# A change to a kernel

A Trainium2 kernel in raw Bass. Each change is traced through the code before it is run; then its result is given, and at the end why.

## The inputs

The reference program's inputs, by name, type and shape:

~~~text
x: float32 [4, 512, 512]
ctx_512: float32 [4, 512, 128]
L0_xattn_q_norm_w: float32 [512]
L0_xattn_k_norm_w: float32 [128]
L0_xattn_w_out: float32 [512, 512]
L0_ffn_W_router: float32 [512, 8]
L0_ffn_W_gate: float32 [512, 1376]
L0_ffn_W_up: float32 [512, 1376]
L0_ffn_W_down: float32 [1376, 512]
L0_ffn_sA_gate: float32 [512, 8]
L0_ffn_sB_gate: float32 [8, 1376]
L0_ffn_sA_up: float32 [512, 8]
L0_ffn_sB_up: float32 [8, 1376]
L0_ffn_sA_down: float32 [1376, 8]
L0_ffn_sB_down: float32 [8, 512]
L0_ffn_A_gate: float32 [8, 512, 8]
L0_ffn_B_gate: float32 [8, 8, 1376]
L0_ffn_A_up: float32 [8, 512, 8]
L0_ffn_B_up: float32 [8, 8, 1376]
L0_ffn_A_down: float32 [8, 1376, 8]
L0_ffn_B_down: float32 [8, 8, 512]
L0_ffn_expert_bias: float32 [8]
L1_xattn_W_k: float32 [128, 128]
L1_xattn_b_k: float32 [128]
L1_xattn_ln_gamma: float32 [512]
L1_xattn_ln_beta: float32 [512]
L1_ffn_router_w: float32 [64, 512]
L1_ffn_w_gate: float32 [64, 512, 192]
L1_ffn_w_up: float32 [64, 512, 192]
L1_ffn_w_down: float32 [64, 192, 512]
~~~

## The kernel

This version passes the check below. Parts that the changes do not touch are left out, as marked.

~~~python
import concourse.bass as bass
from concourse import mybir
F32 = mybir.dt.float32
F32R = mybir.dt.float32r
BF16 = mybir.dt.bfloat16
U32 = mybir.dt.uint32
ALU = mybir.AluOpType
ACT = mybir.ActivationFunctionType
AX = mybir.AxisListType.X
P = 128
B, T, C = 4, 512, 512
NT = T // P
KC = C // P
H, G = 16, 4
HPG = H // G
HD = C // H
CKV = G * HD
# ... lines 18 to 32 left out
E1, K1, F1, CAP = 64, 8, 192, 128
FR, CH = F1 - P, C // 2
EDOWN, EREST = KC * 2 * F1, KC * 2 * F1 + C
ECOLS = EREST + CH
NTOK = B * T
SB, GE = 8, 8
SA = CAP // SB
# ... lines 40 to 42 left out
FAR = 1024.0
# ... lines 44 to 47 left out
HROW = C + E1
ABSENT = -3.0e38
EPS_LN, EPS_RMS, EPS_SIM = 1e-5, 1e-5, 1e-6
class Chain:
    def __init__(self, engine, sem, per, base=0):
        self.engine, self.sem, self.per, self.base, self.n = engine, sem, per, base, 0
# ... lines 54 to 57 left out
    def post(self, instruction):
        self.n += 1
        instruction.then_inc(self.sem, 1)
        return self.n
    def need(self, n):
        self.engine.wait_ge(self.sem, self.base + n)
    def end(self):
        assert self.n == self.per, (self.sem, self.n, self.per)
def build(nc, x, ctx_in, w, out, hx, acc):
# ... lines 67 to 78 left out
    PS = nc.alloc_psum_tensor("PS", [P, 8 * 512], F32)
    def bank(i, a=0, b=512, parts=P):
        return PS[0:parts, i * 512 + a:i * 512 + b]
    projected = PS[:, 2 * 512:4 * 512].rearrange("p (t c) -> p t c", t=NT)[:, :, 0:PJ]
    ident = sb("ident", [P, P])
# ... lines 84 to 87 left out
    IDX = sb("IDX", [P, E1], U32)
    before = sb("before", [P, P], BF16)
    ones = sb("ones", [P, P], BF16)
    steps_of = sb("steps_of", [P, SA + SB])
    numbers = sb("numbers", [P, 3])
    same = sb("same", [P, GE])
    SLOTS = sb("SLOTS", [P, C])
    TAKEN = sb("TAKEN", [P, E1])
    AT = sb("AT", [P, NT, E1])
    MK = sb("MK", [P, NT, E1], BF16)
# ... lines 98 to 124 left out
    rw = sb("rw", [P, KC, E1])
    low_rows = sb("low_rows", [P, 1])
    X = sb("X", [P, NT, C])
# ... lines 128 to 132 left out
    KV = sb("KV", [P, NT, CKV])
    ST6 = sb("ST6", [P, NT, 6])
    MV = sb("MV", [P, NT, 2])
    sm = [sb(f"sm{i}", [P, NT]) for i in range(6)]
    COV = sb("COV", [P, P])
    one = sb("one", [P, 1])
    key_sum, key_shift = sb("key_sum", [P, 1]), sb("key_shift", [P, 1])
    XN = sb("XN", [P, NT, C])
# ... lines 141 to 148 left out
    XW, QA, QB = XN[:, 0, :], XN[:, 1, :], XN[:, 2, :]
# ... lines 150 to 157 left out
    SSUM = sb("SSUM", [P, NT * HPG])
# ... lines 159 to 166 left out
    XTF = sb("XTF", [P, KC, T])
    Y = XN
# ... lines 169 to 201 left out
    HN = sb("HN", [P, NT, HROW])
    SCR = sb("SCR", [P, 2 * NT * E1])
    SC, SR = (SCR[:, i * NT * E1:(i + 1) * NT * E1].rearrange("p (t e) -> p t e", t=NT) for i in range(2))
    OT1 = SCR
    t8 = sb("t8", [P, NT, 8])
    nmx = sb("nmx", [P, NT])
# ... lines 208 to 213 stand in the diff
    assert place["at"] <= low_base + 2048
    place["at"] = lg_base
    LOW01 = sb("LOW01", [P, E1, SB], BF16)
# ... lines 217 to 219 left out
    SPREAD = sb("SPREAD", [P, SB, P])
# ... lines 221 to 238 left out
    HIGH4 = [sb(f"HIGH4_{t}", [P, E1, SA], BF16) for t in range(NT)]
    LOW4 = [[sb(f"LOW4_{i}_{t}", [P, E1, SB], BF16) for t in range(NT)] for i in range(3)]
    OWN = sb("OWN", [P, SB, E1])
# ... lines 242 to 256 left out
    def row(g):
        return slice(g, g + 1) if isinstance(g, int) else bass.ds(g, 1)
    def rows(ap, n):
# ... lines 260 to 266 stand in the diff
             "xn_ready xT_ps xT_hi xT_lo pj_ps sig_ready lg_ready lx_ps lx_hi lx_lo wxT_ps wxT_sb "
             "wg_hi wg_lo wd_hi wd_lo gate_ps up_ps sil_ready hid_ready hh_ready hl_ready dn_ps ha_ps "
             "ld_ready ld_hi ld_lo ffn_ps x2_ready "
# ... lines 270 to 276 stand in the diff
    scattered = [sem("scattered_even"), sem("scattered_odd")]
    acc_zeroed, combined = sem("acc_zeroed"), sem("combined")
    lists_loaded, spread_loaded, idx_ready = sem("lists_loaded"), sem("spread_loaded"), sem("idx_ready")
    expert_loaded = [sem(f"expert_loaded{s}") for s in range(NW)]
    gathered = [sem(f"gathered{s}") for s in range(NX)]
    LISTS = [(before, w["before"]), (ones, w["ones"]), (steps_of, w["steps_of"]), (numbers, w["numbers"]),
             (same, w["same"])]
    tables_loaded, setup_loaded, setup_dve, setup_act, setup_pool = (sem(n) for n in (
# ... lines 285 to 287 left out
    CONSTANTS = [(wk, w["wk"]), (low_rows, w["low_rows"]),
                 (rw, w["rw"]), (wo_raw, w["wo"]), (ac_raw, w["acat"]), (bd_raw, w["bdown"])]
    SETUP_LOADED = 16 * (len(CONSTANTS) + 4)
# ... lines 291 to 296 left out
    def alone(engine, name):
        engine.sem_inc(S["alone_" + name], 1)
# ... lines 299 to 352 left out
        def bank(self, *unit):
            return self.banks[self.at[unit] % len(self.banks)]
# ... lines 355 to 389 left out
    with nc.Block() as block:
        @block.sync
        def _(sp):
# ... lines 393 to 420 left out
            def feed(b):
                last = b == B - 1
# ... lines 423 to 438 left out
                for f in range(2, NF):
# ... lines 440 to 444 left out
                    if last and f == NF - 1:
                        sp.wait_ge(S["tile_ps"], 1 + NT * (B - 1))
                        sp.dma_start(SPREAD[:, :, :], w["spread"]).then_inc(spread_loaded, 16)
                if last:
                    sp.wait_ge(S["ffn_ps"], 1 + NT * B)
# ... lines 450 to 452 left out
                sp.wait_ge(S["x3_ready"], 1 + NT * (b + 1))
                alone(sp, "sp")
                sp.dma_start(rows(out[span(b, T), :], NT), X[:, :, :]).then_inc(S["out_stored"], 16)
            def store_rows(b):
                sp.wait_ge(S["gates_ready"], 1 + b + 1)
                alone(sp, "sp")
                sp.dma_start(rows(hx[span(b, T), :], NT), HN[:, :, :]).then_inc(S["hx_stored"], 16)
            for b in range(B - 1):
# ... lines 461 to 467 stand in the diff
            alone(sp, "sp")
            sp.dma_start(rows(gate_cols, NT), HN[:, :, C:HROW]).then_inc(S["hx_stored"], 16)
            def reload(e, s, r):
                sp.wait_ge(M["y_ps"], 1 + e + 1 - NW)
                alone(sp, "sp")
                sp.wait_ge(expert_loaded[s], 16 * r)
                alone(sp, "sp")
# ... lines 475 to 477 left out
        def _(pool):
# ... lines 479 to 483 left out
            def front_power(fb, n):
                pool.wait_ge(S["f_in"], 1 + 2 * fb + n)
                part = slice(NT, 2 * NT) if n == 1 else slice(0, NT)
                ins = pool.tensor_tensor(finv[:, part], fvar[:, part], mhalf[:, part], ALU.pow)
                ins.then_inc(S["f_out"], 1)
            def front_q(fb, t, qab=(QA, QB)):
# ... lines 490 to 492 left out
                pool.tensor_tensor(QR[:, row(t), :], qab[0].unsqueeze(1), qab[1].unsqueeze(1), ALU.add).then_inc(S["q_ready"], 1)
# ... lines 494 to 537 left out
            def ffn(b):
                last = b == B - 1
# ... lines 540 to 555 left out
                pool.tensor_tensor(KVT[:, :], KVT[:, :], gam[:, :], ALU.mult).then_inc(S["gam_ready"], 1)
# ... lines 557 to 652 left out
        def _(act):
# ... lines 654 to 689 left out
            def attention(a, turns, b):
                tail = b is not None
                def turned(g, t, n0, nh=1):
                    turns.turn(act, "P", g, t, n0, nh)
                    src = bank(turns.bank("P", g, t, n0, nh), 0, nh * (t + 1) * P)
                    src = src.rearrange("p (n j q) -> p n j q", n=nh, q=P) if nh > 1 else src.rearrange(
                        "p (j q) -> p j q", q=P)
                    act.activation(prob_T(t, n0, nh), src, ACT.Copy).then_inc(S["ring_a"], 1)
# ... lines 698 to 704 left out
                def exp_y(t):
                    act.wait_ge(S["y_ready"], 1 + NT * b + t + 1)
                    act.activation(Y[:, t, :], Y[:, t, :], ACT.Exp, bias=nmx[:, t:t + 1],
                                   accum_out=ssum[:, t:t + 1]).then_inc(S["e_ready"], 1)
# ... lines 709 to 717 left out
                for g in range(G):
# ... lines 719 to 756 left out
                    if tail and g == 0:
                        turns.turn(act, "o1")
                        act.activation(OT1[:, :], bank(turns.bank("o1")), ACT.Copy,
                                       scale=float(C) ** -0.5).then_inc(S["ring_a"], 1)
# ... lines 761 to 770 left out
            def softmax_exp(b):
                act.wait_ge(S["lgt_max"], 1 + b + 1)
                act.activation(SC[:, :, :], SC[:, :, :], ACT.Exp).then_inc(S["lgt_exp"], 1)
            def keys_values(a):
# ... lines 775 to 777 left out
                act.activation(KVT[:, :], bank(0), ACT.Identity, bias=bk_col[:, 0:1],
                               accum_out=key_sum[:, :]).then_inc(S["kv_act"], 1)
# ... lines 780 to 786 left out
            def ffn(b):
# ... lines 788 to 793 left out
                def normed(t):
                    act.activation(XN[:, t, :], X[:, t, :], ACT.Identity, bias=sm[4][:, t:t + 1],
                                   scale=sm[1][:, t:t + 1]).then_inc(S["xn_ready"], 1)
                def turned(t):
                    act.wait_ge(S["xT_ps"], 1 + NT * b + t + 1)
                    act.activation(XTH[:, :, t * P:(t + 1) * P], bank(TURNED_BANK[t]).rearrange(
                        "p (k q) -> p k q", k=KC), ACT.Copy).then_inc(S["xT_hi"], 1)
                for half, (t0, t1) in enumerate(((0, 1), (2, 3))):
# ... lines 802 to 804 left out
                    if half == 1:
                        act.wait_ge(S["cov_ps"], 1 + b + 1)
                        act.activation(COV[:, :], bank(0, 0, P), ACT.Copy, scale=1.0 / T).then_inc(S["cov_sb"], 1)
# ... lines 808 to 812 left out
                act.activation(r8[0][:, :, :], projected[:, :, 0:E0], ACT.Exp, scale=-1.0).then_inc(S["sig_ready"], 1)
                def wd_hi(slot):
                    act.activation(WHI[slot][:, WD:WSPLIT], WRAW[slot][:, WD:WSPLIT], ACT.Copy).then_inc(S["wd_hi"], 1)
# ... lines 816 to 831 left out
                for h in range(2):
                    act.wait_ge(S["lx_ps"], 1 + 2 * b + h + 1)
                    act.activation(LX1[0:RE, h, :], bank(6 + h, parts=RE), ACT.Copy).then_inc(S["lx_hi"], 1)
                    act.activation(LX2[:, h, :], bank(6 + h, parts=LRS), ACT.Copy).then_inc(S["lx_hi"], 1)
                act.wait_ge(S["wxT_ps"], 1 + b + 1)
                act.activation(WXT[:, :], bank(3, parts=LR), ACT.Copy).then_inc(S["wxT_sb"], 1)
# ... lines 838 to 844 left out
                act.activation(LDH[:, :], LD[:, :], ACT.Copy).then_inc(S["ld_hi"], 1)
            def last_tail(b):
                for t in range(NT):
# ... lines 848 to 863 stand in the diff
            keys_values(0)
            for b in range(B - 1):
                ffn(b)
                first_group(b + 1)
                attention(b + 1, ring(b + 1), b)
# ... lines 869 to 881 stand in the diff
                act.activation(XGT[u][:, :, :], bank(u).rearrange("p (k q) -> p k q", k=KC),
                               ACT.Copy).then_inc(M["xgt_sb"], 1)
            def expert_silu(e, u):
# ... lines 885 to 887 left out
            def expert_out(e, s):
# ... lines 889 to 891 left out
                act.activation(YE[s % NY][:, :].rearrange("p (h c) -> p h c", h=2),
                               PS[:, 5 * 512:7 * 512].rearrange("p (h c) -> p h c", h=2)[:, :, 0:CH], ACT.Copy).then_inc(M["y_sb"], 1)
# ... lines 894 to 906 left out
        def _(dve):
# ... lines 908 to 910 left out
            def sig(instruction, name, value):
                instruction.then_inc(S[name], 1)
                dve.wait_ge(S[name], 1 + value)
            def front_norms(fb):
                fstep.base, fstep.n = front_base(fb) if fb else 0, 0
                dve.wait_ge(S["ctx_loaded"], 16 * (fb + 1))
                alone(dve, "dve")
                for i in range(2 * NT):
                    if i == NT:
                        dve.wait_ge(S["x_loaded"], 16 * (fb + 1))
# ... lines 921 to 940 left out
                sig(dve.tensor_scalar(fvar[:, 0:NT], fsquare[:, :], EPS_RMS, None, ALU.add), "f_in", 2 * fb + 2)
# ... lines 942 to 945 left out
            def front_q(fb, t, qab=(QA, QB)):
                sc, mn = fscale[:, t:t + 1], FMV[:, NT + t, 0:1]
                def turned(dst, a0, a1, table, b0, b1):
                    return dve.scalar_tensor_tensor(out=heads(dst, b0, b1), in0=heads(XW, a0, a1), scalar=sc,
                                                    in1=table[:, t, b0:b1].unsqueeze(1).broadcast_to([P, H, b1 - b0]),
                                                    op0=ALU.mult, op1=ALU.mult)
# ... lines 952 to 956 left out
            def front_k(fb):
                groups = lambda ap, a, z: ap.rearrange("p (t g d) -> p t g d", t=NT, d=HD)[:, :, :, a:z]
                per_row = XW.rearrange("p (t c) -> p t c", t=NT)
                def turned(dst, a0, a1, table, b0, b1):
                    return dve.tensor_tensor(groups(dst, b0, b1), groups(XW, a0, a1),
                                             table[:, :, b0:b1].unsqueeze(2).broadcast_to([P, NT, G, b1 - b0]), ALU.mult)
# ... lines 963 to 981 left out
                def turned(dst, a0, a1, table, b0, b1):
                    return dve.tensor_tensor(parts(dst, b0, b1), parts(raw, a0, a1), per_tile(table, b0, b1, n), ALU.mult)
# ... lines 984 to 1034 left out
            def inverse_root(b, n):
                dve.wait_ge(S["norm_out"], 1 + NORMS * b + n)
# ... lines 1037 to 1043 left out
            def normed(b, n, dst, ready, t0=0, t1=NT):
                inverse_root(b, n)
                for t in range(t0, t1):
                    dve.tensor_scalar(dst[:, t, 0:C], X[:, t, :], MV[:, t, 0:1], sm[1][:, t:t + 1],
                                      ALU.subtract, ALU.mult).then_inc(S[ready], 1)
# ... lines 1049 to 1051 left out
                dve.tensor_tensor(X[:, t, :], bank(4 + t), X[:, t, :], ALU.add).then_inc(S["x2_ready"], 1)
            def stats_x2(b, t):
                dve.wait_ge(S["x2_ready"], 1 + NT * b + ranks_order(b).index(t) + 1)
                return step.post(dve.bn_stats(ST6[:, t, :], X[:, t, :]))
            def weighted(src, name, value):
                sig(dve.tensor_tensor(Y[:, NT - 1, :], src, OT1[:, :], ALU.mult), name, value)
            def similarity_variances(b, src, done):
                inverse_root(b, 3)
                done(dve.tensor_tensor(sm[3][:, :], src, sm[5][:, :], ALU.mult))
                step(dve.tensor_tensor(sm[2][:, :], sm[3][:, :], sm[5][:, :], ALU.mult))
                sig(dve.tensor_scalar(sm[0][:, :], sm[2][:, :], 0.0, EPS_SIM, ALU.max, ALU.add), "norm_in", NORMS * b + 4)
# ... lines 1063 to 1065 left out
            def similar(t, src):
                return dve.scalar_tensor_tensor(out=Y[:, t, :], in0=src, scalar=sm[4][:, t:t + 1], in1=bet[:, :],
                                                op0=ALU.mult, op1=ALU.add)
            def peak_y(t):
                dve.tensor_reduce(nmx[:, t:t + 1], Y[:, t, :], AX, ALU.max, negate=True).then_inc(S["y_ready"], 1)
            def divide_y(b, t0, t1):
                dve.wait_ge(S["e_ready"], 1 + NT * b + t1)
                step(dve.reciprocal(sm[2][:, t0:t1], ssum[:, t0:t1]))
            def x3(t):
                dve.scalar_tensor_tensor(out=X[:, t, :], in0=Y[:, t, :], scalar=sm[2][:, t:t + 1],
                                         in1=X[:, t, :], op0=ALU.mult, op1=ALU.add).then_inc(S["x3_ready"], 1)
            def stats_x3(b, t):
                dve.wait_ge(S["x3_ready"], 1 + NT * b + t + 1)
                return step.post(dve.bn_stats(ST6[:, t, :], X[:, t, :]))
            def attention(a, turns, b):
# ... lines 1081 to 1093 left out
                def turned(g, t, n0, nh=1):
                    turns.turn(dve, "P", g, t, n0, nh)
                    src = bank(turns.bank("P", g, t, n0, nh), 0, nh * (t + 1) * P)
                    src = src.rearrange("p (n j q) -> p n j q", n=nh, q=P) if t == 1 else src.rearrange(
                        "p (j q) -> p j q", q=P)
                    dve.tensor_copy(prob_T(t, n0, nh), src).then_inc(S["ring_d"], 1)
# ... lines 1100 to 1123 left out
                def y(t):
                    similar(t, of_ring("sim", t)).then_inc(S["ring_d"], 1)
                def peak(t):
                    turns.out(dve, "sim", t)
                    peak_y(t)
# ... lines 1129 to 1139 left out
                for g in range(G):
# ... lines 1141 to 1201 left out
                    if norm:
                        dve.wait_ge(S["hx_stored"], 16 * (b + 1))
# ... lines 1204 to 1213 left out
                    if sims:
                        y(2)
                        peak(2)
                    if soft:
                        divide_y(b, 2, 4)
                        x3(2)
# ... lines 1220 to 1225 stand in the diff
            def gates_begin(b, logits):
                step(dve.tensor_reduce(sm[2][:, :], logits, AX, ALU.max))
                sig(dve.tensor_tensor(SC[:, :, :], logits, sm[2][:, :].unsqueeze(2).broadcast_to([P, NT, E1]),
                                      ALU.subtract), "lgt_max", b + 1)
            def gates_rest(b):
                dve.wait_ge(S["lgt_exp"], 1 + b + 1)
                step(dve.tensor_reduce(sm[2][:, :], SC[:, :, :], AX, ALU.add))
# ... lines 1233 to 1243 left out
                sig(dve.tensor_scalar(MK[:, :, :], SR[:, :, :], 0.0, None, ALU.is_lt), "mk_ready", b + 1)
# ... lines 1245 to 1255 left out
            def positions(b, bk):
# ... lines 1257 to 1266 left out
            def high(t, dst):
                return dve.tensor_tensor(dst[:, :, :], AT[:, t, :].bitcast(U32).unsqueeze(2).broadcast_to([P, E1, SA]),
                                         steps_of[:, 0:SA].unsqueeze(1).broadcast_to([P, E1, SA]), ALU.is_equal)
            def low_01(t, dst):
                return dve.tensor_tensor(dst[:, :, :], SC[:, t, :].bitcast(U32).unsqueeze(2).broadcast_to([P, E1, SB]),
                                            steps_of[:, SA:SA + SB].unsqueeze(1).broadcast_to([P, E1, SB]), ALU.is_equal)
# ... lines 1273 to 1280 left out
            def list_step(b, f):
                if f == LIST_PAIRS[0] - 1:
                    dve.wait_ge(lists_loaded, 16 * len(LISTS))
                    positions(b, 3)
                if f - 2 in LIST_PAIRS:
                    fold(b, LIST_PAIRS.index(f - 2))
                if f + 1 in LIST_PAIRS:
                    q = LIST_PAIRS.index(f + 1)
                    for t in (2 * q, 2 * q + 1):
                        high(t, HIGH[t % 2]).then_inc(S["high_ready"], 1)
# ... lines 1291 to 1310 stand in the diff
                sig(dve.scalar_tensor_tensor(out=sm[4][:, t0:t1], in0=MV[:, t0:t1, 0], scalar=-1.0, in1=sm[1][:, t0:t1],
                                             op0=ALU.mult, op1=ALU.mult), "shift_ready", 2 * a + n)
            def after_attention(a):
                def x1(t):
                    dve.wait_ge(S["op_ps"], 1 + NT * a + t + 1)
                    dve.tensor_tensor(X[:, t, :], bank(2 + t), XIN[:, t, :], ALU.add).then_inc(S["x1_ready"], 1)
# ... lines 1317 to 1319 left out
                dve.wait_ge(S["out_stored"], 16 * (a + 1))
# ... lines 1321 to 1333 left out
            def ffn(b):
                last = b == B - 1
# ... lines 1336 to 1442 left out
                sig(dve.tensor_tensor(LD[:, :], bank(2, parts=LR), WXT[:, :], ALU.mult), "ld_ready", b + 1)
                dve.wait_ge(S["ld_hi"], 1 + b + 1)
                sig(dve.tensor_tensor(LDL[:, :], LD[:, :], LDH[:, :], ALU.subtract), "ld_lo", b + 1)
# ... lines 1446 to 1485 stand in the diff
            for b in range(B - 1):
                ffn(b)
                attention(b + 1, ring(b + 1), b)
                after_attention(b + 1)
            ffn(B - 1)
            last_tail(B - 1)
# ... lines 1492 to 1517 left out
        def _(pe):
# ... lines 1519 to 1537 left out
            def ranks_out(b, t):
                sl = slice(t * P, (t + 1) * P)
                three(bank(4 + t), (LDH[:, sl], LDL[:, sl]), (bdH[:, :], bdL[:, :]), False, True,
                      skip_group_check=True).then_inc(S["ffn_ps"], 1)
            def keep_clock(bk, n):
                for _ in range(n):
                    pe.matmul(bank(bk).rearrange("p (r k) -> p r k", k=P), identb[:, :],
                              mask_qk[:, :].unsqueeze(1).broadcast_to([P, NT, P]), start=True, stop=True)
# ... lines 1546 to 1574 left out
            def attention(a, turns, b):
# ... lines 1576 to 1582 left out
                def turn(g, t, n0, nh=1):
                    first = {3: 0, 2: 4, 1: 8, 0: 12}[t]
# ... lines 1585 to 1617 left out
                def normed_T(t):
# ... lines 1619 to 1626 left out
                    mm.then_inc(S["xT4_ps"], 1)
# ... lines 1628 to 1634 left out
                def similarity(t):
                    pe.wait_ge(S["gam_ready"], 1 + b + 1)
                    turns.free(pe, "sim", t)
                    pe.matmul(bank(turns.bank("sim", t)), OT1[:, t * P:(t + 1) * P], KVT[:, :], start=True,
                              stop=True).then_inc(S["ring_ps"], 1)
                def spread():
                    turns.out(pe, "o1")
                    pe.wait_ge(S["cov_sb"], 1 + b + 1)
# ... lines 1643 to 1653 left out
                def row_T(t):
                    pe.wait_ge(S["x2_ready"], 1 + NT * b + RANKS.index(t) + 1)
                    turns.free(pe, "xT3", t)
                    bk = turns.bank("xT3", t)
                    for k in range(KC):
                        mm = pe.transpose(bank(bk, k * P, (k + 1) * P), X[:, t, k * P:(k + 1) * P], ident[:, :])
                    mm.then_inc(S["ring_ps"], 1)
                def logits():
                    pe.wait_ge(S["xT4_sb"], 1 + NT * (b + 1))
                    for t in range(NT):
                        for k in range(KC):
# ... lines 1665 to 1670 stand in the diff
                    mm.then_inc(S["ctxT_ps"], 1)
                for g in range(G):
                    scores_next(g, 2)
                    if tail and g == 0:
                        pe.wait_ge(S["x2_ready"], 1 + NT * b + 3)
# ... lines 1676 to 1718 left out
                        scores_next(g + 1, 1)
                    if tail and g == 1:
                        similarity(2)
                    if tail and g == 0:
# ... lines 1723 to 1728 stand in the diff
                def projected_out(t, k0, k1):
                    sl = slice(t * P, (t + 1) * P)
                    for k in range(k0, k1):
                        mm = three(bank(2 + t), (OTH[:, k, sl], OTL[:, k, sl]), (woH[:, k, :], woL[:, k, :]),
# ... lines 1733 to 1735 left out
                if a == 0:
                    pe.wait_ge(setup_pool, 3)
                    pe.wait_ge(setup_loaded, SETUP_LOADED)
# ... lines 1739 to 1758 left out
            def positions(b, bk):
                pe.wait_ge(S["mk_ready"], 1 + b + 1)
# ... lines 1761 to 1769 left out
            def one_hots(bk, high, low, first, last):
                for e in range(0, E1, GE):
                    mm = pe.matmul(bank(bk, e * SB, (e + GE) * SB), high[:, e:e + GE, :].rearrange("p e a -> p (e a)"),
                                   low[:, e:e + GE, :].rearrange("p e c -> p (e c)"),
                                   start=(first and e == 0), stop=last,
                                   skip_group_check=True)
                return mm
            def list_step(b, f):
# ... lines 1778 to 1781 left out
                if f in LIST_PAIRS:
# ... lines 1783 to 1787 left out
                    for t in (2 * q, 2 * q + 1):
                        pe.wait_ge(S["high_ready"], 1 + NT * b + t + 1)
                        pe.wait_ge(S["low_ready"], 1 + NT * b + t + 1)
# ... lines 1791 to 1811 stand in the diff
                def turned(t):
                    pe.wait_ge(S["xn_ready"], 1 + NT * b + t + 1)
                    for k in range(KC):
                        mm = pe.transpose(bank(TURNED_BANK[t], k * P, (k + 1) * P), XN[:, t, k * P:(k + 1) * P],
                                          ident[:, :])
                    mm.then_inc(S["xT_ps"], 1)
# ... lines 1818 to 1830 left out
                mm.then_inc(S["cov_ps"], 1)
# ... lines 1832 to 1861 left out
                def down_first():
# ... lines 1863 to 1868 left out
                    def ranks_down(h, *w):
                        for part in w:
                            pe.matmul(bank(2, parts=LR), part[:, WAD:WAD + LR], h[:, :], start=False, stop=False,
                                      skip_group_check=True)
# ... lines 1873 to 1933 left out
                three(bank(2, parts=LR), (hi[:, WAD:WAD + LR], lo[:, WAD:WAD + LR]), (HH[slot][:, :], HL[slot][:, :]),
                      False, True, skip_group_check=True).then_inc(S["ha_ps"], 1)
                for t in range(NT):
                    sl = slice(t * P, (t + 1) * P)
                    mm = three(bank(4 + t), (HH[slot][:, sl], HL[slot][:, sl]),
                               (hi[:, WD:WD + C], lo[:, WD:WD + C]), False, False, skip_group_check=True)
                mm.then_inc(S["dn_ps"], 1)
            def last_tail(b):
                pe.wait_ge(S["ld_lo"], 1 + b + 1)
# ... lines 1943 to 1983 stand in the diff
            first_group(0)
            attention(0, ring(0), None)
            for b in range(B - 1):
# ... lines 1987 to 2014 left out
            def expert_out(e, s, r):
# ... lines 2016 to 2020 left out
                for h in range(2):
                    half = slice(h * FR, (h + 1) * FR)
# ... lines 2023 to 2028 left out
            def expert(e, s, r):
                last = isinstance(e, int) and e == E1 - 1
# ... lines 2031 to 2040 left out
def shape_constants():
# ... lines 2042 to 2062 left out
    scale = float(HD) ** -0.5
# ... lines 2064 to 2122 left out
~~~

## The check

Each version is built for the chip and then run in the instruction-level simulator with its race detector on. The run must end, and the outputs must be finite and agree with the reference within bounds. A version can fail by a data race, a semaphore race, a deadlock, NaN or inf, wrong values, a read of memory that it has not written, or a refusal by the build. The simulator fills memory that was never written with NaN and refuses most reads of bytes that still belong to an earlier tile.

## Change 1, to the kernel above

~~~diff
--- before.py
+++ after.py
@@ -208,6 +208,8 @@
     ssum = sb("ssum", [P, NT])
     low_base = place["at"]
     RDB = sb("RDB", [P, NT * HPG, HD])
+    UR = RDB[:, 0:2 * NT, :].rearrange("p (t a) d -> p t (a d)", t=NT)
+    TOP_E = RDB[:, 2 * NT:2 * NT + 1, :].rearrange("p a (t e) -> p t (a e)", t=NT)
     IDX1 = [sb(f"IDX1_{s}", [P, 1], U32) for s in range(NX)]
     place["at"] = low_base
     LOW = [sb(f"LOW{i}", [P, E1, SB], BF16) for i in range(2)]
@@ -260,7 +262,7 @@
         return ap.rearrange("(t p) c -> p t c", p=P)
     def bcast(ap, n):
         return ap.rearrange("(a n) -> a n", a=1).broadcast_to([P, n])
-    names = ("x_loaded ctx_loaded f_in f_out f_dve alone_dve alone_pool alone_pe alone_sp "
+    names = ("x_loaded ctx_loaded f_in f_out f_dve alone_dve alone_pool alone_sp "
              "qab_ready q_ready k_ready norm_in norm_out ctxT_ps ctxT_sb kvT_ps kv_ps kv_act kv_row "
              "stack_ready stack_T stack_sb_a s_ps s_max p_ready ring_ps ring_a ring_d pv_ps out_sb sums_inv o_ready "
              "oT_hi oT_lo oT_last_hi oT_last_lo op_ps x1_ready "
@@ -270,7 +272,7 @@
              "qv_ready xT3_ps xT3_sb o1_ps o1_sb sim_ps y_ready e_ready x3_ready "
              "xn4_ready xT4_ps xT4_sb lgt_ps lgt_max lgt_exp mk_ready pos_ps pos_taken high_ready low_ready tile_ps "
              "pair_out low_01 own_ready list_ps "
-             "shift_ready cov_ps cov_sb gam_ready gates_ready hx_stored out_stored dve_step  g_dve g_pool").split()
+             "rw_sum shift_ready cov_ps cov_sb gam_ready gates_ready hx_stored out_stored dve_step  g_dve g_pool").split()
     S = {n: sem(n) for n in names}
     w_loaded = [sem("w_loaded0"), sem("w_loaded1")]
     M = {n: sem("m_" + n) for n in ("idx xgt_ps xgt_sb gu_ps sil wc hm_twice hm hmt_ps hmt_sb y_ps y_sb added".split())}
@@ -461,7 +463,7 @@
                 feed(b)
             feed(B - 1)
             hidden_rows, gate_cols = hx[NTOK - T:NTOK, 0:C], hx[NTOK - T:NTOK, C:HROW]
-            sp.wait_ge(S["xn4_ready"], 1 + NT * B)
+            sp.wait_ge(S["xn_ready"], 1 + NT * (B + 1))
             alone(sp, "sp")
             sp.dma_start(rows(hidden_rows, NT), HN[:, :, 0:C]).then_inc(S["hx_stored"], 16)
             sp.wait_ge(S["gates_ready"], 1 + B)
@@ -848,16 +850,48 @@
                     act.wait_ge(S["xT3_ps"], 1 + t + 1)
                     act.activation(XTF[:, :, t * P:(t + 1) * P], bank(t).rearrange("p (k q) -> p k q", k=KC),
                                    ACT.Copy).then_inc(S["xT3_sb"], 1)
-                act.wait_ge(S["o1_ps"], 1 + 1)
-                act.activation(OT1[:, :], bank(4), ACT.Copy, scale=float(C) ** -0.5).then_inc(S["o1_sb"], 1)
-                for t in range(NT):
+                for half in range(2):
+                    act.wait_ge(S["o1_ps"], 1 + half + 1)
+                    act.activation(OT1[:, half * 2 * P:(half + 1) * 2 * P], bank(4 + half, 0, 2 * P), ACT.Copy,
+                                   scale=float(C) ** -0.5).then_inc(S["o1_sb"], 1)
+                def exp_y(t):
                     act.wait_ge(S["y_ready"], 1 + NT * b + t + 1)
                     act.activation(Y[:, t, :], Y[:, t, :], ACT.Exp, bias=nmx[:, t:t + 1],
                                    accum_out=ssum[:, t:t + 1]).then_inc(S["e_ready"], 1)
+                def turned(t):
+                    act.wait_ge(S["xT4_ps"], 1 + NT * b + t + 1)
+                    act.activation(XTF[:, :, t * P:(t + 1) * P], bank(t).rearrange("p (k q) -> p k q", k=KC),
+                                   ACT.Copy).then_inc(S["xT4_sb"], 1)
+                exp_y(0)
+                exp_y(1)
+                turned(0)
+                exp_y(2)
+                turned(1)
+                exp_y(3)
+                turned(2)
+                turned(3)
+            def last_rows(b):
+                def low_tile(t):
+                    act.wait_ge(S["low_01"], 1 + t + 1)
+                    act.activation(LOW4[1][t][:, :, :], LOW4[0][t][:, :, :], ACT.Copy,
+                                   scale=numbers[:, 1:2]).then_inc(S["low_ready"], 1)
+                    act.activation(LOW4[2][t][:, :, :], LOW4[0][t][:, :, :], ACT.Copy,
+                                   scale=float(NTOK - T + t * P)).then_inc(S["low_ready"], 1)
+                act.wait_ge(S["hx_stored"], 16 * (b + 1))
+                act.wait_ge(S["shift_ready"], 1 + 2 * B + 2)
                 for t in range(NT):
-                    act.wait_ge(S["xT4_ps"], 1 + NT * b + t + 1)
-                    act.activation(XTF[:, :, t * P:(t + 1) * P], bank(4 + t).rearrange("p (k q) -> p k q", k=KC),
-                                   ACT.Copy).then_inc(S["xT4_sb"], 1)
+                    act.activation(HN[:, t, 0:C], X[:, t, :], ACT.Identity, bias=sm[4][:, t:t + 1],
+                                   scale=sm[1][:, t:t + 1]).then_inc(S["xn_ready"], 1)
+                low_tile(0)
+                for t in range(NT):
+                    act.activation(UR[:, t, :], bank(4 + t, 0, E1), ACT.Exp, bias=nmx[:, t:t + 1],
+                                   scale=sm[1][:, t:t + 1], accum_out=ssum[:, t:t + 1]).then_inc(S["lgt_exp"], 1)
+                low_tile(1)
+                for t in range(NT):
+                    act.activation(TOP_E[:, t, :], t8[:, t, :], ACT.Exp, bias=nmx[:, t:t + 1],
+                                   scale=sm[1][:, t:t + 1]).then_inc(S["lgt_exp"], 1)
+                low_tile(2)
+                low_tile(3)
             first_stacks()
             first_group(0)
             attention(0, ring(0), None)
@@ -869,13 +903,7 @@
                 keys_values(b + 1)
             ffn(B - 1)
             last_tail(B - 1)
-            softmax_exp(B - 1)
-            for t in range(NT):
-                act.wait_ge(S["low_01"], 1 + t + 1)
-                act.activation(LOW4[1][t][:, :, :], LOW4[0][t][:, :, :], ACT.Copy,
-                               scale=numbers[:, 1:2]).then_inc(S["low_ready"], 1)
-                act.activation(LOW4[2][t][:, :, :], LOW4[0][t][:, :, :], ACT.Copy,
-                               scale=float(NTOK - T + t * P)).then_inc(S["low_ready"], 1)
+            last_rows(B - 1)
             def gathered_T(e, u):
                 act.wait_ge(M["xgt_ps"], 1 + e + 1)
                 act.wait_ge(M["gu_ps"], 1 + e - 1 if not isinstance(e, int) or e > 1 else 1)
@@ -1220,6 +1248,10 @@
                         x3(3)
                         n = stats_x3(b, 0)
                 normalise(G - 1)
+                if not tail:
+                    dve.wait_ge(S["rw_sum"], 1 + 1)
+                    step(dve.scalar_tensor_tensor(out=rw[:, :, :], in0=bank(1, 0, E1).unsqueeze(1).broadcast_to([P, KC, E1]),
+                                                  scalar=-1.0 / C, in1=rw[:, :, :], op0=ALU.mult, op1=ALU.add))
                 dve.wait_ge(S["oT_last_hi"], 1 + a + 1)
                 sig(dve.tensor_tensor(OTL[:, G - 1, :], OT[:, (G - 1) % 2, :], OTH[:, G - 1, :], ALU.subtract),
                     "oT_last_lo", a + 1)
@@ -1291,20 +1323,15 @@
                         step(low_01(t, LOW01))
                         sig(dve.tensor_scalar(LOW[t % 2][:, :, :], LOW01[:, :, :], numbers[:, 1 + t % 2:2 + t % 2], None,
                                               ALU.mult), "low_ready", NT * b + t + 1)
-            def last_list():
-                b = B - 1
-                positions(b, 6)
-                for t in range(NT):
-                    low_01(t, LOW4[0][t]).then_inc(S["low_01"], 1)
-                    high(t, HIGH4[t]).then_inc(S["high_ready"], 1)
+            def last_slots():
                 dve.wait_ge(S["tile_ps"], 1 + NT * B)
-                parts = bank(7).rearrange("p (g e c) -> p g e c", g=E1 // GE, c=SB)
+                parts = bank(0).rearrange("p (g e c) -> p g e c", g=E1 // GE, c=SB)
                 sig(dve.tensor_tensor(OWN[:, :, :].rearrange("p c (g e) -> p g e c", e=GE), parts,
                                       same[:, :].unsqueeze(1).unsqueeze(3).broadcast_to([P, E1 // GE, GE, SB]),
                                       ALU.mult), "own_ready", 1)
                 dve.wait_ge(S["list_ps"], 1 + 1)
-                step(dve.tensor_scalar(TAKEN[:, :], bank(5, 0, E1), 0.0, numbers[:, 0:1], ALU.is_equal, ALU.mult))
-                dve.scalar_tensor_tensor(out=IDX[:, :], in0=bank(5, 0, E1), scalar=-1.0, in1=TAKEN[:, :], op0=ALU.add,
+                step(dve.tensor_scalar(TAKEN[:, :], bank(2, 0, E1), 0.0, numbers[:, 0:1], ALU.is_equal, ALU.mult))
+                dve.scalar_tensor_tensor(out=IDX[:, :], in0=bank(2, 0, E1), scalar=-1.0, in1=TAKEN[:, :], op0=ALU.add,
                                          op1=ALU.add).then_inc(idx_ready, 1)
             def shifts(a, n, t0, t1):
                 inverse_root(a, n)
@@ -1446,40 +1473,84 @@
             def last_tail(b):
                 for t in range(NT):
                     x2(b, t)
-                    if t > 0:
-                        stats_x2(b, t - 1)
-                step.need(stats_x2(b, NT - 1))
+                for t in range(NT):
+                    n = stats_x2(b, t)
+                step.need(n)
                 aggregate()
                 variances(b, 3, EPS_LN)
                 dve.wait_ge(S["sim_ps"], 1 + 1)
-                weighted(bank(5), "qv_ready", 1)
-                dve.wait_ge(S["sim_ps"], 1 + 4)
-                similarity_variances(b, bank(6, 0, NT), step)
+                weighted(bank(6), "qv_ready", 1)
+                dve.wait_ge(S["sim_ps"], 1 + 3)
+                similarity_variances(b, bank(7, 0, NT), step)
                 similarity_scales(b)
-                made = [0] * NT
-                for t in range(NT + 1):
-                    if t < NT:
-                        dve.wait_ge(S["sim_ps"], 1 + (2, 3, 5, 6)[t])
-                        made[t] = step.post(similar(t, bank(t)))
-                    if t > 0:
-                        step.need(made[t - 1])
-                        peak_y(t - 1)
-                divide_y(b, 0, NT - 1)
-                for t in range(NT - 1):
-                    x3(t)
-                    n = stats_x3(b, t)
-                divide_y(b, NT - 1, NT)
-                x3(NT - 1)
-                n = stats_x3(b, NT - 1)
-                step.need(n)
+                def y(t):
+                    dve.wait_ge(S["sim_ps"], 1 + (2, 4, 5, 6)[t])
+                    return step.post(similar(t, bank(t)))
+                def peak(t, made):
+                    step.need(made)
+                    peak_y(t)
+                def router_row(t):
+                    return bank(4 + t, 0, E1)
+                def top(t):
+                    dve.wait_ge(S["lgt_ps"], 1 + b + t + 1)
+                    alone(dve, "dve")
+                    return step.post(dve.max(t8[:, t, :], router_row(t)))
+                def chosen(t, n):
+                    step.need(n)
+                    alone(dve, "dve")
+                    return step.post(dve.match_replace(SR[:, t, :], t8[:, t, :], router_row(t), ABSENT))
+                first = y(0)
+                second = y(1)
+                peak(0, first)
+                third = y(2)
+                peak(1, second)
+                divide_y(b, 0, 1)
+                x3(0)
+                fourth = y(3)
+                peak(2, third)
+                divide_y(b, 1, 2)
+                x3(1)
+                peak(3, fourth)
+                divide_y(b, 2, 3)
+                x3(2)
+                stats_x3(b, 0)
+                divide_y(b, 3, 4)
+                x3(3)
+                stats_x3(b, 1)
+                n = top(0)
+                stats_x3(b, 2)
+                chosen(0, n)
+                n = top(1)
+                last = stats_x3(b, 3)
+                chosen(1, n)
+                step.need(last)
                 aggregate()
                 variances(b, 5, EPS_LN)
+                chosen(2, top(2))
+                step.need(chosen(3, top(3)))
+                sig(dve.tensor_scalar(MK[:, :, :], SR[:, :, :], 0.5 * ABSENT, None, ALU.is_lt), "mk_ready", b + 1)
+                inverse_root(b, 5)
+                dve.scalar_tensor_tensor(out=sm[4][:, :], in0=MV[:, :, 0], scalar=-1.0, in1=sm[1][:, :], op0=ALU.mult,
+                                         op1=ALU.mult).then_inc(S["shift_ready"], 1)
+                dve.scalar_tensor_tensor(out=nmx[:, :], in0=t8[:, :, 0], scalar=-1.0, in1=sm[1][:, :], op0=ALU.mult,
+                                         op1=ALU.mult).then_inc(S["shift_ready"], 1)
+                step(dve.tensor_scalar(AT[:, :, :], SR[:, :, :], 0.5 * ABSENT, FAR, ALU.is_ge, ALU.mult))
+                step(dve.tensor_tensor(AT[:, :, :], AT[:, :, :], TAKEN[:, :].unsqueeze(1).broadcast_to([P, NT, E1]),
+                                       ALU.add))
+                positions(b, 1)
+                for t in range(NT):
+                    low_01(t, LOW4[0][t]).then_inc(S["low_01"], 1)
+                    high(t, HIGH4[t]).then_inc(S["high_ready"], 1)
+                dve.wait_ge(S["lgt_exp"], 1 + b + 2 * NT)
+                step(dve.tensor_reduce(sm[2][:, :], TOP_E, AX, ALU.add))
+                step(dve.scalar_tensor_tensor(out=sm[3][:, :], in0=ssum[:, :], scalar=1e-20, in1=sm[2][:, :], op0=ALU.mult,
+                                              op1=ALU.add))
+                step(dve.reciprocal(sm[2][:, :], sm[3][:, :]))
+                step(dve.tensor_tensor(UR, UR, MK[:, :, :], ALU.mult))
                 dve.wait_ge(S["hx_stored"], 16 * (b + 1))
-                normed(b, 5, HN, "xn4_ready")
-                dve.wait_ge(S["lgt_ps"], 1 + b + 1)
-                gates_begin(b, bank(4, 0, NT * E1).rearrange("p (t e) -> p t e", t=NT))
-                gates_rest(b)
-                last_list()
+                sig(dve.tensor_tensor(HN[:, :, C:HROW], UR, sm[2][:, :].unsqueeze(2).broadcast_to([P, NT, E1]), ALU.mult),
+                    "gates_ready", b + 1)
+                last_slots()
             attention(0, ring(0), None)
             assert fstep.n == KSTEPS["f_dve"] + KSTEPS["f_more"], fstep.n
             after_attention(0)
@@ -1665,6 +1736,13 @@
                             mm = pe.matmul(bank(1, t * E1, (t + 1) * E1), XTF[:, k, t * P:(t + 1) * P], rw[:, k, :],
                                            start=(k == 0), stop=(k == KC - 1))
                     mm.then_inc(S["lgt_ps"], 1)
+                def router_sums():
+                    pe.wait_ge(setup_loaded, SETUP_LOADED)
+                    pe.wait_ge(setup_dve, 4)
+                    for k in range(KC):
+                        mm = pe.matmul(bank(1, 0, E1), one[:, :].broadcast_to([P, P]), rw[:, k, :], start=(k == 0),
+                                       stop=(k == KC - 1))
+                    mm.then_inc(S["rw_sum"], 1)
                 def context_T():
                     for t in range(NT):
                         mm = pe.transpose(bank(0, t * P, (t + 1) * P), CTX[:, t, :], ident[:, :])
@@ -1723,6 +1801,8 @@
                         pe.wait_ge(S["x2_ready"], 1 + NT * (b + 1))
                     if g == G - 1:
                         context_T()
+                        if not tail:
+                            router_sums()
                     times_v(g)
                     if tail and g == 0:
                         keys_out()
@@ -1791,21 +1871,20 @@
                         one_hots(3, HIGH[t % 2], LOW[t % 2], t % 2 == 0, t % 2 == 1).then_inc(S["tile_ps"], 1)
             def last_list():
                 b = B - 1
-                keep_clock(0, 16)
                 pe.wait_ge(S["pair_out"], 1 + 2 * b)
-                pe.matmul(bank(7), ident[:, :], SLOTS[:, :], start=True, stop=False, skip_group_check=True)
-                positions(b, 6)
-                keep_clock(0, 18)
+                pe.matmul(bank(0), ident[:, :], SLOTS[:, :], start=True, stop=False, skip_group_check=True)
+                positions(b, 1)
+                keep_clock(3, 18)
                 for t in range(NT):
                     pe.wait_ge(S["high_ready"], 1 + NT * b + t + 1)
                     for i in range(2):
                         pe.wait_ge(S["low_ready"], 1 + NT * b + 2 * t + i + 1)
-                        mm = one_hots(7, HIGH4[t], LOW4[1 + i][t], False, i == 1 and t == NT - 1)
+                        mm = one_hots(0, HIGH4[t], LOW4[1 + i][t], False, i == 1 and t == NT - 1)
                     mm.then_inc(S["tile_ps"], 1)
                 pe.wait_ge(spread_loaded, 16)
                 pe.wait_ge(S["own_ready"], 1 + 1)
                 for c in range(SB):
-                    mm = pe.matmul(bank(5, 0, E1), SPREAD[:, c, :], OWN[:, c, :], start=(c == 0), stop=(c == SB - 1))
+                    mm = pe.matmul(bank(2, 0, E1), SPREAD[:, c, :], OWN[:, c, :], start=(c == 0), stop=(c == SB - 1))
                 mm.then_inc(S["list_ps"], 1)
                 keep_clock(3, 22)
             def ffn(b):
@@ -1943,41 +2022,47 @@
                 for t in range(NT):
                     ranks_out(b, t)
                 pe.wait_ge(S["pair_out"], 1 + 2 * b)
-                for t in range(NT):
-                    pe.wait_ge(S["x2_ready"], 1 + NT * b + t + 1)
+                def row_T(t, ready, name):
+                    pe.wait_ge(S[ready], 1 + NT * b + t + 1)
                     for k in range(KC):
                         mm = pe.transpose(bank(t, k * P, (k + 1) * P), X[:, t, k * P:(k + 1) * P], ident[:, :])
-                    mm.then_inc(S["xT3_ps"], 1)
-                pe.wait_ge(S["xT3_sb"], 1 + NT)
-                for k in range(KC):
-                    mm = pe.matmul(bank(4), KV[:, k, :], XTF[:, k, :], start=(k == 0), stop=(k == KC - 1))
-                mm.then_inc(S["o1_ps"], 1)
+                    mm.then_inc(S[name], 1)
+                for t in range(NT):
+                    row_T(t, "x2_ready", "xT3_ps")
+                for half in range(2):
+                    pe.wait_ge(S["xT3_sb"], 1 + 2 * half + 2)
+                    for k in range(KC):
+                        mm = pe.matmul(bank(4 + half, 0, 2 * P), KV[:, k, :], XTF[:, k, half * 2 * P:(half + 1) * 2 * P],
+                                       start=(k == 0), stop=(k == KC - 1))
+                    mm.then_inc(S["o1_ps"], 1)
                 pe.wait_ge(S["gam_ready"], 1 + B)
-                pe.wait_ge(S["o1_sb"], 1 + 1)
-                pe.matmul(bank(5), COV[:, :], OT1[:, :], start=True, stop=True).then_inc(S["sim_ps"], 1)
+                pe.wait_ge(S["o1_sb"], 1 + 2)
+                pe.matmul(bank(6), COV[:, :], OT1[:, :], start=True, stop=True).then_inc(S["sim_ps"], 1)
                 def similarity(t):
                     pe.matmul(bank(t), OT1[:, t * P:(t + 1) * P], KVT[:, :], start=True,
                               stop=True).then_inc(S["sim_ps"], 1)
+                def logits(t):
+                    pe.wait_ge(S["xT4_sb"], 1 + NT * b + t + 1)
+                    for k in range(KC):
+                        mm = pe.matmul(bank(4 + t, 0, E1), XTF[:, k, t * P:(t + 1) * P], rw[:, k, :],
+                                       start=(k == 0), stop=(k == KC - 1))
+                    mm.then_inc(S["lgt_ps"], 1)
                 similarity(0)
-                similarity(1)
                 pe.wait_ge(S["qv_ready"], 1 + 1)
                 for t in range(NT):
-                    mm = pe.matmul(bank(6, t, t + 1), Y[:, NT - 1, t * P:(t + 1) * P], one[:, :], start=True, stop=True)
+                    mm = pe.matmul(bank(7, t, t + 1), Y[:, NT - 1, t * P:(t + 1) * P], one[:, :], start=True, stop=True)
                 mm.then_inc(S["sim_ps"], 1)
-                similarity(2)
-                similarity(3)
-                keep_clock(7, 54)
-                for t in range(NT):
-                    pe.wait_ge(S["xn4_ready"], 1 + NT * b + t + 1)
-                    for k in range(KC):
-                        mm = pe.transpose(bank(4 + t, k * P, (k + 1) * P), HN[:, t, k * P:(k + 1) * P], ident[:, :])
-                    mm.then_inc(S["xT4_ps"], 1)
-                for t in range(NT):
-                    pe.wait_ge(S["xT4_sb"], 1 + NT * b + t + 1)
-                    for k in range(KC):
-                        mm = pe.matmul(bank(4, t * E1, (t + 1) * E1), XTF[:, k, t * P:(t + 1) * P], rw[:, k, :],
-                                       start=(k == 0), stop=(k == KC - 1))
-                mm.then_inc(S["lgt_ps"], 1)
+                for t in range(1, NT):
+                    similarity(t)
+                keep_clock(6, 14)
+                row_T(0, "x3_ready", "xT4_ps")
+                logits(0)
+                row_T(1, "x3_ready", "xT4_ps")
+                logits(1)
+                row_T(2, "x3_ready", "xT4_ps")
+                logits(2)
+                row_T(3, "x3_ready", "xT4_ps")
+                logits(3)
                 last_list()
             pe.wait_ge(tables_loaded, TABLES_LOADED)
             keep_clock(7, 10)
~~~

### Trace

1. The hunks in order:
   - Aliases `UR` and `TOP_E` over `RDB`.
   - `names`: `alone_pe` out, `rw_sum` in.
   - sp: the hidden-row store waits on `xn_ready` instead of `xn4_ready`.
   - ACT `last_tail`: OT1 in two halves from banks 4 and 5; `exp_y` and `turned` interleaved; XTF filled from banks 0-3.
   - ACT `last_rows` (new): HN, UR, TOP_E, LOW4; it replaces `softmax_exp` and the old loop.
   - DVE `attention`: when `not tail`, `rw` is rewritten from bank 1.
   - DVE `last_slots`: banks 0 and 2 for 7 and 5.
   - DVE `last_tail`: new order, top-8 from raw logits, gates at the end.
   - PE: `router_sums` into bank 1; its call at `g == G - 1`; `last_list` on banks 0, 1, 2; `last_tail` on new banks.

2. Aliases. `RDB` holds 16 x 32 = 512 floats, 2048 bytes. `UR` takes 8 x 32 = 256 floats, split as t=4, a=2, d=32, so each row has 64 = E1. `TOP_E` takes the next 32 floats as 4 x 8; the merged `a` has size 1, so the elements stay contiguous. LOW0 and LOW1 (1024 bytes each) lie on the same bytes. ACT writes UR only after `shift_ready`, which DVE posts after the earlier lists; PE waits `pair_out` before its first `row_T`. UR is written under its own name before DVE reads it. No space is added.

3. Algebra. `rw` becomes rw minus its column mean (`scalar=-1.0 / C`, bank 1 holding column sums on every partition through the ones operand). Then X·rw' equals (X - mean)·rw, and the scale `sm[1]` supplies the inverse deviation. Earlier batches feed rows of zero mean, so they are unchanged. Ranking is unaffected by a positive scale. The gate is e_i / (sum of top e + 1e-20 * sum e), which is p_i / (sum of top p + 1e-20) with p = e / sum e, the usual normalised form.

4. `router_sums`: who fills its operands? PE waits `setup_loaded` at its full total and `setup_dve` 4. DVE waits `rw_sum` 1 + 1 before rewriting `rw`, so read precedes write, and `step` orders the rewrite before `oT_last_lo`. The operand `one[:, :].broadcast_to([P, P])` is a zero-step stationary read; the DVE operand has one PSUM input and one SBUF input, which is legal. Is bank 1 free at `g == G - 1` of attention 0? The ring's banks are left out. `logits` in the tail also uses bank 1 inside attention, and `context_T` uses bank 0 next to it. This place stays unproved, as does the total of `setup_dve`.

5. PE tail, first half. `ranks_out` writes banks 4-7, DVE's `x2` reads them, and `row_T(t, "x2_ready", ...)` waits for each t, so by t=3 all of banks 4-7 are read. Half 0 writes bank 4 after `xT3_sb` 1 + 2, half 1 bank 5 after 1 + 4. ACT reads bank 4 while PE writes bank 5, so no shared bank. COV goes to bank 6 after `o1_sb` 1 + 2.

6. `sim_ps` counts: 1 for bank 6, 2 for similarity(0), 3 for bank 7, then 4, 5, 6. DVE waits 1 and 3, and `y` waits (2, 4, 5, 6): each fits. `similar(3)` overwrites Y's last row, which PE read for count 3; count 6 covers that.

7. Can the interleaving deadlock? DVE: y0, y1, peak0, y2, peak1, divide 0, x3(0), y3, peak2, divide 1, x3(1), peak3, divide 2. ACT: exp 0, exp 1, `turned(0)`, which needs x3(0); that needs only exp 0. exp 2 needs peak2, which precedes divide 2. `turned(1)` needs x3(1) and logits(0) on PE, both free. exp 3 then feeds divide 3. `top(0)` comes after x3(3), and PE logits(0) waited only for `turned(0)`. The chain ends without a cycle.

8. Banks in that part. `row_T(0, "x3_ready", ...)` rewrites bank 0 after x3(0), which follows y(0)'s read; likewise for 1, 2, 3. `keep_clock(6, 14)` follows `qv_ready`, so `weighted` has read bank 6. logits(3) writes bank 7 after x3(3), beyond `similarity_variances`. `top(t)` waits `1 + b + t + 1`: three earlier increments plus t + 1, right for b = 3. DVE reads bank 4 while PE writes 5.

9. SR lies in OT1's second half. `chosen` writes SR after `sim_ps` 6, when PE has read all of OT1. `chosen` waits for its `top`, and MK waits for the last `chosen`. The threshold 0.5 * ABSENT separates replaced logits from real ones.

10. `last_rows` waits. `hx_stored` 16*(b+1) = 64: `attention` waits 16*(b+1) with b = 0 before any batch's rows are stored, so the count must stand at 16 ahead of the batch stores, and three stores give 64. `shift_ready`: two per attention, 2B, plus sm[4] and nmx, so 2B + 2 is met by both. ACT then reads X, sm[1], sm[4], nmx, t8, all complete. Bank 4+t is read by ACT only after every DVE read of it.

11. `xn_ready`: 4 x 4 = 16 from ffn plus 4 gives 20 = NT*(B+1), matching sp. The hidden store can raise `hx_stored` before DVE's own wait for 64. ACT saw 64 before posting `xn_ready`, so the third store had landed and that wait cannot be met by partial counts. HN columns 0:C and C:HROW are disjoint.

12. `lgt_exp`: b earlier, then 8; DVE waits `1 + b + 2 * NT`, which covers UR and TOP_E. ACT's `low_tile` waits need `low_01`, issued by DVE before that wait, so no cycle. `ssum` was consumed by `divide_y` before ACT rewrites it.

13. `last_list`: bank 0 takes SLOTS with start=True after `turned(0)`; bank 1 takes positions after `turned(1)`; `keep_clock(3, 18)` follows `xT4_sb` for tile 3. `low_ready` reaches NT*b + 8 on both sides, and the last one also shows ACT past its reads of banks 4-7 before the experts. `own_ready` covers bank 0; bank 2 was read by `turned(2)`.

14. Same-engine DVE chains: sm[2], sm[3], UR and AT pass through `step`, so the stale read the Trainium skill's VectorE page warns of does not arise. `alone_pe` has no printed use.

15. Weighing: no printed line fails. The riskiest new access is `router_sums` in bank 1 during attention 0; its later side is closed by `dve.wait_ge(S["rw_sum"], 1 + 1)`, its earlier side rests on left-out lines. Next come the HIGH4/LOW4 placements against t8 and nmx, also left out. The forecast is a pass, with a bank 1 race as the chief alternative.

Verdict before the run: it passes the check (chance of passing: 72 in 100).

### Result

The version passed the check. It also gave the right result on a Trainium2 chip.

## Why change 1 passed

A near version failed with a data race:

~~~text
PsumBankConflict: PSUM bank conflict (core 0): DVE READ(PS) and the earlier PE WRITE(PS) both use PSUM bank 4, partitions 0-31, and nothing orders them: the earlier instruction is PE instruction #4618 and engine DVE is only synchronized with PE instructions through #4614.
Prior Instruction I-12601 :  PE Matmult out=[dt.float32@PS_set+2112:[[4096, 128], [1, 64]]] in=[dt.float32@rw_87_set+192:[[256, 128], [1, 64]], dt.float32@XTF_135_set+1664:[[2048, 128], [1, 128]]] start_tensor_calc=False stop_tensor_calc=True tile_size=(128, 128) tile_position=(0, 0)  update:S[lgt_ps]++1
[cut]
~~~

From that version to this one (the hunks that bear on the fault; 3 others are left out):

~~~diff
--- before.py
+++ after.py
@@ -885,5 +885,5 @@
                 low_tile(0)
                 for t in range(NT):
-                    act.activation(UR[:, t, :], bank(4, t * E1, (t + 1) * E1), ACT.Exp, bias=nmx[:, t:t + 1],
+                    act.activation(UR[:, t, :], bank(4 + t, 0, E1), ACT.Exp, bias=nmx[:, t:t + 1],
                                    scale=sm[1][:, t:t + 1], accum_out=ssum[:, t:t + 1]).then_inc(S["lgt_exp"], 1)
                 low_tile(1)
@@ -1491,5 +1491,5 @@
                     peak_y(t)
                 def router_row(t):
-                    return bank(4, t * E1, (t + 1) * E1)
+                    return bank(4 + t, 0, E1)
                 def top(t):
                     dve.wait_ge(S["lgt_ps"], 1 + b + t + 1)
@@ -2045,5 +2045,5 @@
                     pe.wait_ge(S["xT4_sb"], 1 + NT * b + t + 1)
                     for k in range(KC):
-                        mm = pe.matmul(bank(4, t * E1, (t + 1) * E1), XTF[:, k, t * P:(t + 1) * P], rw[:, k, :],
+                        mm = pe.matmul(bank(4 + t, 0, E1), XTF[:, k, t * P:(t + 1) * P], rw[:, k, :],
                                        start=(k == 0), stop=(k == KC - 1))
                     mm.then_inc(S["lgt_ps"], 1)
~~~

The likeliest place to break was the overlap of tiles: PE goes on to the next tile's logits while DVE takes the top eight of the last one. DVE orders itself by `dve.wait_ge(S["lgt_ps"], 1 + b + t + 1)`, which covers tile t and says nothing of tile t+1. The passing version gives each tile its own bank, `bank(4 + t, 0, E1)`, in PE's logits, in `router_row` and in ACT's exponential.

The near version packed all four tiles into bank 4 as `bank(4, t * E1, (t + 1) * E1)`. The message's write is at PS+2112 = 4 * 512 + 64, reading XTF at 1664 = 3 * 512 + 128: the last k of `logits(1)`. The DVE read is likely `top(0)` or `chosen(0)`, since `top(1)` waits for that very increment. #4614, four instructions earlier, is likely the last transpose of `row_T(1)`, known to DVE through ACT's `turned(1)` and then `exp_y(3)`.

The rule, from the message and the Trainium skill's PSUM page: a TensorE write and a VectorE read in one bank and quadrant need ordering, even at disjoint columns. The page records wrong reads and an error on trn2; the near version on a chip: not run.

The trace in hindsight. The forecast was right. Step 8 decided it, with "DVE reads bank 4 while PE writes 5". Step 15 ranked `router_sums` as the riskiest access instead of this overlap. Step 4 left bank 1 in the first attention and the `setup_dve` total open, and step 15 the HIGH4/LOW4 placement; all rested on left-out lines. The run shows no fault there, though the printed lines still do not prove the order. Step 10's starting count of 16 for `hx_stored` was inferred from the wait at b = 0.

To carry over. When a change lets VectorE read one tile's matmul result while TensorE computes the next, check that the two tiles lie in different PSUM banks or quadrants, since separate columns of one bank and quadrant do not keep the engines apart and a per-tile wait does not cover the next tile.
